# Reordered iteration plan: hidden-layer matmuls issued ahead of their GELUs, and explicit activation-table warm-ups on ScalarE

A Trainium2 kernel in raw Bass, reviewed for correctness before it was run.

## The reference

~~~python
import numpy as np
import jax
import jax.numpy as jnp
def _softmax(x, axis=-1):
    return jax.nn.softmax(x, axis=axis)
def _gelu(x):
    return jax.nn.gelu(x, approximate=True)
def _silu(x):
    return jax.nn.silu(x)
def _sigmoid(x):
    return jax.nn.sigmoid(x)
def _layernorm(x, axis=-1, eps=1e-05):
    m = jnp.mean(x, axis=axis, keepdims=True)
    v = jnp.var(x, axis=axis, keepdims=True)
    return (x - m) / jnp.sqrt(v + eps)
def _scatter_add(tgt, idx, src, axis=0):
    return tgt.at[idx].add(src)
def _segment_sum(src, seg, n):
    return jax.ops.segment_sum(src, seg, n)
kernel_name = 'mk_seq_postln_d1_jaxref_r4_1cc643'
def setup_inputs(seed: int=0):
    np.random.seed(seed)
    _w = jnp.asarray
    def _L0_attn_setup():
        import jax, jax.numpy as jnp
        import numpy as np
        B, T, C = (4, 512, 256)
        H = 16
        D = C // H
        key = jax.random.key(seed)
        k1, k2, k3, k4, k5 = jax.random.split(key, 5)
        s = 0.02
        return {'x': jax.random.normal(k1, (B, T, C), dtype=jnp.float32), 'Wqkv': jax.random.normal(k2, (C, 3 * C), dtype=jnp.float32) * s, 'bqkv': jnp.zeros((3 * C,), dtype=jnp.float32), 'Wout': jax.random.normal(k3, (C, C), dtype=jnp.float32) * s, 'bout': jnp.zeros((C,), dtype=jnp.float32)}
    _L0_attn_in = _L0_attn_setup()
    def _L0_ffn_setup():
        import jax, jax.numpy as jnp
        import numpy as np
        D_IN, D_HID = (256, 1024)
        def _ternary(key, shape):
            return jax.random.randint(key, shape, -1, 2).astype(jnp.float32)
        def _tlin(x, w, s):
            return jnp.einsum('bsi,oi->bso', x, w) * s
        key = jax.random.key(seed)
        ks = jax.random.split(key, 12)
        inv = lambda fan: 1.0 / np.sqrt(fan).astype(np.float32)
        return {'x': jax.random.normal(ks[0], (4, 512, D_IN), dtype=jnp.float32), 'w1_w': _ternary(ks[1], (D_HID, D_IN)), 'w1_s': jax.random.uniform(ks[2], (D_HID,), dtype=jnp.float32) * inv(D_IN), 'w2_w': _ternary(ks[3], (D_HID, D_IN)), 'w2_s': jax.random.uniform(ks[4], (D_HID,), dtype=jnp.float32) * inv(D_IN), 'h1_w': _ternary(ks[5], (D_HID, D_HID)), 'h1_s': jax.random.uniform(ks[6], (D_HID,), dtype=jnp.float32) * inv(D_HID), 'h2_w': _ternary(ks[7], (D_HID, D_HID)), 'h2_s': jax.random.uniform(ks[8], (D_HID,), dtype=jnp.float32) * inv(D_HID), 'w3_w': _ternary(ks[9], (D_IN, D_HID)), 'w3_s': jax.random.uniform(ks[10], (D_IN,), dtype=jnp.float32) * inv(D_HID)}
    _L0_ffn_in = _L0_ffn_setup()
    _d = {'L0_attn_x': _L0_attn_in['x'], 'L0_attn_Wqkv': _L0_attn_in['Wqkv'], 'L0_attn_bqkv': _L0_attn_in['bqkv'], 'L0_attn_Wout': _L0_attn_in['Wout'], 'L0_attn_bout': _L0_attn_in['bout'], 'L0_ffn_w1_w': _L0_ffn_in['w1_w'], 'L0_ffn_w1_s': _L0_ffn_in['w1_s'], 'L0_ffn_w2_w': _L0_ffn_in['w2_w'], 'L0_ffn_w2_s': _L0_ffn_in['w2_s'], 'L0_ffn_h1_w': _L0_ffn_in['h1_w'], 'L0_ffn_h1_s': _L0_ffn_in['h1_s'], 'L0_ffn_h2_w': _L0_ffn_in['h2_w'], 'L0_ffn_h2_s': _L0_ffn_in['h2_s'], 'L0_ffn_w3_w': _L0_ffn_in['w3_w'], 'L0_ffn_w3_s': _L0_ffn_in['w3_s']}
    _x0 = _d['L0_attn_x']
    _d['L0_attn_x'] = jax.random.normal(jax.random.fold_in(jax.random.key(seed), 1), (16, 512, 256), dtype=_x0.dtype)
    del _x0
    return _d
def reference(L0_attn_x, L0_attn_Wqkv, L0_attn_bqkv, L0_attn_Wout, L0_attn_bout, L0_ffn_w1_w, L0_ffn_w1_s, L0_ffn_w2_w, L0_ffn_w2_s, L0_ffn_h1_w, L0_ffn_h1_s, L0_ffn_h2_w, L0_ffn_h2_s, L0_ffn_w3_w, L0_ffn_w3_s):
    def _L0_attn_ref(x, Wqkv, bqkv, Wout, bout):
        import jax, jax.numpy as jnp
        import numpy as np
        B, T, C = (4, 512, 256)
        H = 16
        D = C // H
        b, t, c = x.shape
        scale = D ** (-0.5)
        qkv = x @ Wqkv + bqkv
        qkv = qkv.reshape(b, t, 3, H, D)
        q = qkv[:, :, 0].transpose(0, 2, 1, 3)
        k = qkv[:, :, 1].transpose(0, 2, 1, 3)
        v = qkv[:, :, 2].transpose(0, 2, 1, 3)
        att = jnp.einsum('bhqd,bhkd->bhqk', q, k) * scale
        causal = jnp.tril(jnp.ones((t, t), dtype=bool))
        att = jnp.where(causal, att, -jnp.inf)
        att = jax.nn.softmax(att, axis=-1)
        y = jnp.einsum('bhqk,bhkd->bhqd', att, v)
        y = y.transpose(0, 2, 1, 3).reshape(b, t, c)
        return y @ Wout + bout
    def _L0_ffn_ref(x, w1_w, w1_s, w2_w, w2_s, h1_w, h1_s, h2_w, h2_s, w3_w, w3_s):
        import jax, jax.numpy as jnp
        import numpy as np
        D_IN, D_HID = (256, 1024)
        def _ternary(key, shape):
            return jax.random.randint(key, shape, -1, 2).astype(jnp.float32)
        def _tlin(x, w, s):
            return jnp.einsum('bsi,oi->bso', x, w) * s
        h = jax.nn.silu(_tlin(x, w1_w, w1_s)) * _tlin(x, w2_w, w2_s)
        h = jax.nn.gelu(_tlin(h, h1_w, h1_s), approximate=False)
        h = jax.nn.gelu(_tlin(h, h2_w, h2_s), approximate=False)
        return _tlin(h, w3_w, w3_s)
    x = L0_attn_x
    x = _layernorm(x + _L0_attn_ref(x, L0_attn_Wqkv, L0_attn_bqkv, L0_attn_Wout, L0_attn_bout), axis=-1)
    x = _layernorm(x + _L0_ffn_ref(x, L0_ffn_w1_w, L0_ffn_w1_s, L0_ffn_w2_w, L0_ffn_w2_s, L0_ffn_h1_w, L0_ffn_h1_s, L0_ffn_h2_w, L0_ffn_h2_s, L0_ffn_w3_w, L0_ffn_w3_s), axis=-1)
    return x
_drawn_inputs = setup_inputs
def setup_inputs(seed=0):
    import zlib
    import numpy as np
    out = dict(_drawn_inputs(seed))
    spreads = {'L0_attn_bqkv': (0.0, 0.1), 'L0_attn_bout': (0.0, 0.1)}
    factors = {'L0_attn_Wqkv': 4.786,
     'L0_ffn_w1_w': 8.0,
     'L0_ffn_w1_s': 8.0,
     'L0_ffn_w2_w': 8.0,
     'L0_ffn_w2_s': 8.0,
     'L0_ffn_h1_w': 8.0,
     'L0_ffn_h1_s': 8.0,
     'L0_ffn_h2_w': 8.0,
     'L0_ffn_h2_s': 8.0,
     'L0_ffn_w3_w': 8.0,
     'L0_ffn_w3_s': 8.0}
    for name, (base, spread) in spreads.items():
        noise = np.random.default_rng([zlib.crc32(name.encode()), seed]).standard_normal(out[name].shape)
        drawn = base * np.exp(spread * noise) if base else spread * noise
        out[name] = jnp.asarray(drawn.astype(out[name].dtype))
    for name, factor in factors.items():
        out[name] = (out[name] * factor).astype(out[name].dtype)
    return out
~~~

## The kernel before

This version passed the check below.

Parts that the change does not touch are left out, as marked.

~~~python
from contextlib import ExitStack
import numpy as np
import concourse.bass as bass
from concourse import mybir
F32 = mybir.dt.float32
F32R = mybir.dt.float32r
BF16 = mybir.dt.bfloat16
I32 = mybir.dt.int32
ACT = mybir.ActivationFunctionType
ALU = mybir.AluOpType
AX_X = mybir.AxisListType.X
P = 128
B, T, C = 16, 512, 256
H = 16
D = C // H
HID = 1024
SCALE = float(D) ** -0.5
EPS = 1e-5
NEG = -3.0e38
LOW_CHUNK = 2048
LOW_BITS = 0xFFF
CB = C // P
KB = HID // P
TB = T // P
HALF = T // 2
G = 4
NG = H // G
PAIRS = G // 2
PARTS = 4
SROWS = PARTS * D
NM_ROWS = 32 + G
VW = D + 1
NP_BUF = 4
MISC = 3
def plan_iteration():
    steps = []
    def add(kind, off, *args):
        steps.append((kind, off, args))
    def exps(g, between):
        e = 0
        for kt in range(TB):
            for p in range(PAIRS):
                add("exp", 0, g, kt, p)
                steps.extend(between.get(e, []))
                e += 1
            if kt:
                add("pv", 0, g, kt - 1)
    def last_pv(g):
        add("pv", 0, g, TB - 1)
        add("o_out", 0, g)
        add("stack", 0 if g + 2 < NG else 1, (g + 2) % NG)
    def hidden(layer, off, half, after):
        for j in range(KB):
            add(layer, off, half, j)
            if "pv" in after.get(j, []):
                last_pv(after[j][1])
                steps.extend(after[j][2:])
            else:
                steps.extend(after.get(j, []))
            add("h_rest", off, layer, half, j)
    def maxes(off, g):
        return [("max", off, (g, t, p)) for t in reversed(range(TB)) for p in range(PAIRS)]
    def gated(off, half, at, others):
        between = {e: list(more) for e, more in others.items()}
        for e, n in at:
            between.setdefault(e, []).append(("gu", off, (half, n)))
            if n:
                between[e].append(("ffn_hi", off, (half, n - 1)))
        return between
    m = maxes(0, 1)
    add("y", -1, 0)
    exps(0, {0: [("y", -1, (1,))], 2: [("ln1_stats", -1, ())], 3: [("qk", 0, (3,))], 4: [m[0]], 5: [m[1]], 6: [m[2]]})
    hidden("h2", -2, 1, {0: ["pv", 0, m[3]], 1: [m[4]], 2: [m[5]], 3: [m[6], m[7]], 4: [("neg_max", 0, (1,))]})
    add("ffn_out", -2, 1)
    add("ln1", -1)
    add("ln2_stats", -2, 1)
    add("load_xT", 1)
    m = maxes(0, 2)
    steps.append(m[0])
    exps(1, gated(-1, 0, [(3, 0), (4, 1), (4, 2), (5, 3), (5, 4), (6, 5), (7, 6), (7, 7)],
                  {0: [m[1]], 1: [("x1_turn", -1, (0,))], 2: [("x1_turn", -1, (1,)), ("ln2", -2, (1,))]}))
    add("load_x", 0)
    steps.append(m[2])
    add("ffn_hi", -1, 0, KB - 1)
    last_pv(1)
    hidden("h1", -1, 0, {0: [m[3]], 1: [m[4]], 2: [m[5]], 3: [m[6], m[7]], 4: [("neg_max", 0, (2,))]})
    m = maxes(0, 3)
    add("qk", 1, 0)
    exps(2, {e + 2: [m[e]] for e in range(4)})
    hidden("h2", -1, 0, {0: ["pv", 2, m[4]], 1: [m[5]], 2: [m[6], m[7]], 3: [("neg_max", 0, (3,)), ("qk", 1, (1,))]})
    add("ffn_out", -1, 0)
    add("ln2_stats", -1, 0)
    m = maxes(1, 0)
    add("gu", -1, 1, 0)
    exps(3, gated(-1, 1, [(1, 1), (2, 2), (3, 3), (4, 4), (5, 5), (6, 6), (7, 7)], {3: [("ln2", -1, (0,))]}))
    steps.append(m[0])
    add("ffn_hi", -1, 1, KB - 1)
    last_pv(3)
    add("qk", 1, 2)
    hidden("h1", -1, 1, {0: [m[1], ("v", 1, (0,)), ("den", 0, ())], 1: [m[2], ("v", 1, (1,))],
                         2: [m[3], ("v", 1, (2,)), ("rec_save", 0, ())], 3: [m[4], ("v", 1, (3,)), ("rec_load", 0, ())],
                         4: [m[5], m[6], m[7]], 5: [("neg_max", 1, (0,))], 7: [("den_turn", 0, ())]})
    return steps
STEPS = plan_iteration()
BANKED = [s for s in STEPS if s[0] in
          ("qk", "v", "gu", "h1", "h2", "ffn_out", "y", "x1_turn", "neg_max")]
def ring_banks():
    at, banks = 0, {}
    for kind, off, args in STEPS:
        n = 2 if kind == "den_turn" else 1 if (kind, off, args) in BANKED else 0
        for m in range(n):
            key = (kind, off, args + (m,)) if kind == "den_turn" else (kind, off, args)
            banks[key] = at % MISC
            at += 1
    return banks
BANKS = ring_banks()
def steps_of(i):
    return [s for s in STEPS if i is None or 0 <= i + s[1] < B]
def over(nc, base, name, shape, dt):
    return nc.alloc_sbuf_tensor_at(name, shape, dt, offset=base)
def build(nc, x, xT, w_qk, w_v, w_out, w_ffn, cols_in, b_out, s3, out):
    with ExitStack() as ctx:
        def sb(name, shape, dt=F32):
            return ctx.enter_context(nc.sbuf_tensor(name, shape, dt))
        def psum(name, shape):
            return ctx.enter_context(nc.psum_tensor(name, shape, F32))
        def sem(name):
            return ctx.enter_context(nc.semaphore(name))
        def dram(name, shape):
            return nc.dram_tensor(name, shape, F32, kind="Internal").ap()
        W1 = sb("W1", [P, CB, HID], F32R)
        W2 = sb("W2", [P, CB, HID], F32R)
# ... lines 133 to 135 left out
        FFN = (W1, W2, H1, H2, W3)
# ... lines 137 to 144 left out
        low_at = nc.sbuf_base
        Xhi = sb("Xhi", [P, KB, HALF], F32R)
        low = over(nc, low_at, "low_bits", [P, LOW_CHUNK], I32)
        Xlo = sb("Xlo", [P, KB, HALF], F32R)
        Yhi = sb("Yhi", [P, KB, HALF], F32R)
        Ylo = sb("Ylo", [P, KB, HALF], F32R)
        x1Thi = sb("x1Thi", [P, CB, T], F32R)
        x1Tlo = sb("x1Tlo", [P, CB, T], F32R)
        full_g = sb("full_g", [P, 2, HALF])
        full_h = sb("full_h", [P, 2, HALF])
        xr = sb("xr", [P, TB, C])
        x1 = sb("x1", [P, TB, C])
        z = sb("z", [P, 2, C])
        probs = sb("probs", [P, NP_BUF, 2, T])
        c_at = nc.sbuf_base
        c_hi = sb("c_hi", [P, T], F32R)
        th = over(nc, c_at, "th", [P, 2, HALF], F32)
        c_lo = sb("c_lo", [P, T], F32R)
        xTs = sb("xTs", [P, CB, T])
        nm = sb("nm", [NM_ROWS, T], F32R)
        mask = sb("mask", [P, T], BF16)
        ident = sb("ident", [P, P])
        sel = sb("sel", [H, CB, P])
        b_tot = sb("b_tot", [P, C])
        s3b = sb("s3b", [P, C])
        cols = sb("cols", [P, 40])
        bqk_c, bv_c = cols[:, 0:NG], cols[:, 4:6]
        s1_c, s2_c, sh1_c, sh2_c = (cols[:, 8 * n:8 * n + 8] for n in (1, 2, 3, 4))
        mx = sb("mx", [P, TB, G])
        dn = sb("dn", [P, H * T // P])
        st1, mv1, rs1 = sb("st1", [P, TB, 6]), sb("mv1", [P, TB, 2]), sb("rs1", [P, TB])
        st2, mv2, rs2 = sb("st2", [P, 2, 6]), sb("mv2", [P, 2, 2]), sb("rs2", [P, 2])
        minus_half = sb("minus_half", [P, TB])
        lowmax = sb("lowmax", [P, 1])
        ones_c = sb("ones_c", [P, 1])
        flag = sb("flag", [1, 1], I32)
        pS = psum("pS", [P, 2, T])
        pM = psum("pM", [P, 2, T])
        pO = psum("pO", [P, T])
        ring = psum("ring", [P, MISC, T])
        raw = [dram(f"raw{n}", w.shape) for n, w in enumerate(w_ffn)]
        qk_d = dram("qk_d", [NG, P, PARTS, T])
        den_d = dram("den_d", [H, T])
        rec_d = dram("rec_d", [H, T])
        xT_in, x_in, params_in, raw_in, weights_in = map(sem, ("xT_in", "x_in", "params_in", "raw_in", "weights_in"))
        const_rows, osb_set = sem("const_rows"), sem("osb_set")
        qk_saved, nm_in, o_moved = map(sem, ("qk_saved", "nm_in", "o_moved"))
        stack_in = [sem("stack_in0"), sem("stack_in1")]
        den_in, rec_saved, rec_in, stored = map(sem, ("den_in", "rec_saved", "rec_in", "stored"))
        qk_ready, v_ready, e_ready, m_ready, pv_done = map(sem, ("qk_ready", "v_ready", "e_ready", "m_ready", "pv_done"))
        nt_ready, xt_ready, gu_ready, h_ready = map(sem, ("nt_ready", "xt_ready", "gu_ready", "h_ready"))
        f_ready, y_ready, r_ready = map(sem, ("f_ready", "y_ready", "r_ready"))
        qk_hi, exp_done, tanh_done, x_hi, h_full = map(sem, ("qk_hi", "exp_done", "tanh_done", "x_hi", "h_full"))
        o_out, nm_hi_done, x1_hi, v_copied = map(sem, ("o_out", "nm_hi_done", "x1_hi", "v_copied"))
        qk_lo, m_done, nm_lo_done, gated, ffn_full, h_lo = map(sem, ("qk_lo", "m_done", "nm_lo_done", "gated", "ffn_full", "h_lo"))
        x1_lo, rc_done, o_norm, ln1, ln2 = map(sem, ("x1_lo", "rc_done", "o_norm", "ln1", "ln2"))
        mask_done, x_lo, xr_ready, ln1_pow, ln2_pow = map(sem, ("mask_done", "x_lo", "xr_ready", "ln1_pow", "ln2_pow"))
        consts, setup_v, setup_t, passed = map(sem, ("consts", "setup_v", "setup_t", "passed"))
        LN1, LN2 = 7, 12
        N_PARAMS = 6
        SAVES = 16 * 5
        N_CONSTS = 9
        def need(eng, s, n):
            if not (isinstance(n, int) and n <= 0):
                eng.wait_ge(s, n)
        def held(eng):
            eng.sem_inc(passed, 1)
        def pipeline(eng, body):
            for i in (-1, 0, 1, 2):
                body(i, steps_of(i))
            with eng.Fori(3, B - 1) as i:
                body(i, steps_of(None))
            for i in (B - 1, B, B + 1):
                body(i, steps_of(i))
        def e_of(g, kt, p):
            return (g * TB + kt) * PAIRS + p
        HEADS = NG * TB * G
        def u_of(kind, half, j):
            return (2 * half + (kind == "h2")) * KB + j
        def e_cols(kt):
            return T - kt * P
        def m_cols(t):
            return (t + 1) * P
        block = ctx.enter_context(nc.Block())
        @block.sync
        def _(sp):
            sp.dma_start(Wqk[:], w_qk.rearrange("(c p) g n -> p c g n", p=P)).then_inc(params_in, 16)
            sp.dma_start(cols[:], cols_in).then_inc(params_in, 16)
            sp.dma_start(xTs[:], xT[0].rearrange("(c p) t -> p c t", p=P)).then_inc(xT_in, 16)
            sp.wait_ge(osb_set, 2)
# ... lines 235 to 239 left out
            sp.dma_start(s3b[:], s3.rearrange("(a n) -> a n", a=1).broadcast_to([P, C])).then_inc(params_in, 16)
            def move(i, steps):
                for kind, off, a in steps:
                    b = i + off
                    if kind == "load_xT" and not (isinstance(b, int) and b == 0):
                        sp.wait_ge(qk_ready, b * NG)
                        held(sp)
                        sp.dma_start(xTs[:], xT[bass.ds(b, 1)].rearrange("a (c p) t -> p (a c) t", p=P)).then_inc(xT_in, 16)
                    elif kind == "load_x":
                        if isinstance(b, int) and b == 0:
                            sp.wait_ge(raw_in, 16 * len(FFN))
                            for w, r in zip(FFN, raw):
                                sp.dma_start(w[:].bitcast(F32), r.rearrange("(k p) n -> p k n", p=P)).then_inc(weights_in, 16)
                        need(sp, ln1, b * LN1)
                        held(sp)
                        sp.dma_start(xr[:], x[bass.ds(b, 1)].rearrange("a (t p) c -> p (a t) c", p=P)).then_inc(x_in, 16)
                    elif kind == "qk":
                        g, = a
                        sp.wait_ge(qk_lo, b * NG + g + 1)
                        for part, src, rows in ((0, c_hi, slice(0, P)), (1, c_hi, slice(0, G * D)), (1, c_lo, slice(G * D, P)),
                                                (2, c_lo, slice(0, G * D)), (2, c_hi, slice(G * D, P))):
                            sp.dma_start(qk_d[g, rows, part], src[rows].bitcast(F32)).then_inc(qk_saved, 16)
                    elif kind == "stack":
                        g, = a
                        slot = g % 2
                        sp.wait_ge(qk_saved, (b * NG + g + 1) * SAVES)
                        held(sp)
                        need(sp, e_ready, b * HEADS + (g - 1) * TB * G)
                        if g < 2 and isinstance(b, int) and b == 0:
                            sp.wait_ge(const_rows, 16 * NG)
                        held(sp)
                        for dst, qk in ((Qs, 0), (Ks, 1)):
                            rows = qk_d[g, qk * G * D:(qk + 1) * G * D].rearrange("(p s d) r n -> (s d r) p n", p=PAIRS, s=2)
                            sp.dma_start(dst[:, slot].bitcast(F32), rows).then_inc(stack_in[slot], 16)
                    elif kind == "neg_max":
                        g, = a
                        sp.wait_ge(nm_lo_done, b * NG + g + 1)
# ... lines 277 to 280 left out
                    elif kind == "o_out":
# ... lines 282 to 284 left out
                        if g == 0:
                            need(sp, y_ready, b * 2)
                        held(sp)
                        for j in range(G):
                            at = 64 * (g % 2) + D * j
                            sp.dma_start(Oc[at:at + D, g // 2], Osb[32 * j:32 * j + D]).then_inc(o_moved, 16)
                        sp.dma_start(den_d[g * G:(g + 1) * G], Osb[D:P:32, :]).then_inc(o_moved, 16)
                    elif kind == "den":
                        sp.wait_ge(o_moved, (b + 1) * (NG * 80))
                        sp.dma_start(dn[:], den_d.rearrange("h (c n) -> (h c) n", n=H * T // P)).then_inc(den_in, 16)
                    elif kind == "rec_save":
                        sp.wait_ge(rc_done, b + 1)
                        sp.dma_start(rec_d.rearrange("h (c n) -> (h c) n", n=H * T // P), dn[:]).then_inc(rec_saved, 16)
                    elif kind == "rec_load":
                        sp.wait_ge(rec_saved, (b + 1) * 16)
                        sp.dma_start(Osb[0:H], rec_d).then_inc(rec_in, 16)
                    elif kind == "ln2":
                        half, = a
                        sp.wait_ge(ln2, b * LN2 + 6 * half + 6)
                        held(sp)
                        sp.dma_start(out[bass.ds(b, 1)].rearrange("a (t p) c -> p (a t) c", p=P)[:, 2 * half:2 * half + 2],
# ... lines 306 to 314 left out
        def _(pool):
            nc.gpsimd.memset(ident[:], 0.0).then_inc(consts, 1)
            nc.gpsimd.memset(mask[:], 0.0).then_inc(consts, 1)
            nc.gpsimd.memset(sel[:], 1.0).then_inc(consts, 1)
            nc.gpsimd.memset(minus_half[:], -0.5).then_inc(consts, 1)
            nc.gpsimd.memset(ones_c[:], 1.0).then_inc(consts, 1)
            nc.gpsimd.memset(Vo[:], 1.0).then_inc(consts, 1)
            pool.wait_ge(consts, 6)
            nc.gpsimd.affine_select(out=ident[:], in_=ident[:], compare_op=ALU.not_equal, fill=1.0, base=0,
                                    pattern=[[-1, P]], channel_multiplier=1).then_inc(consts, 1)
            tri = mask[:, T - P:T]
            nc.gpsimd.affine_select(out=tri, in_=tri, compare_op=ALU.is_ge, fill=NEG, base=0,
                                    pattern=[[-1, P]], channel_multiplier=1).then_inc(consts, 1)
            heads = sel[:].rearrange("h c (e d) -> h (c e) d", d=D)
            nc.gpsimd.affine_select(out=heads, in_=heads, compare_op=ALU.is_equal, fill=0.0, base=0,
                                    pattern=[[-1, H], [0, D]], channel_multiplier=1).then_inc(consts, 1)
            def work(i, steps):
                for kind, off, a in steps:
                    b = i + off
                    if kind == "exp":
                        g, kt, p = a
                        e = e_of(g, kt, p)
                        pool.wait_ge(exp_done, b * HEADS + 2 * e + 2)
                        held(pool)
                        tri_p = probs[:, e % NP_BUF, :, 0:P]
                        nc.gpsimd.affine_select(out=tri_p, in_=tri_p, compare_op=ALU.is_ge, fill=0.0, base=0,
                                                pattern=[[0, 2], [1, P]], channel_multiplier=-1).then_inc(mask_done, 1)
                    elif kind == "ffn_hi":
                        half, j = a
                        pool.wait_ge(x_hi, b * (2 * KB) + half * KB + j + 1)
                        nc.gpsimd.tensor_tensor(Xlo[:, j], full_g[:, j % 2], Xhi[:, j].bitcast(F32),
                                                ALU.subtract).then_inc(x_lo, 1)
                    elif kind == "load_x":
                        if isinstance(b, int) and b == 0:
                            pool.wait_ge(setup_v, 4)
                        pool.wait_ge(x_in, (b + 1) * 16)
                        for t in range(TB):
                            add_b = nc.gpsimd.tensor_tensor(xr[:, t], xr[:, t], b_tot[:], ALU.add)
                        add_b.then_inc(xr_ready, 1)
                    elif kind == "ln1_stats":
                        pool.wait_ge(ln1, b * LN1 + 6)
                        nc.gpsimd.tensor_tensor(rs1[:], rs1[:], minus_half[:], ALU.pow).then_inc(ln1_pow, 1)
                    elif kind == "ln2":
                        half, = a
                        pool.wait_ge(ln2, b * LN2 + 6 * half + 5)
                        nc.gpsimd.tensor_tensor(rs2[:], rs2[:], minus_half[:, 0:2], ALU.pow).then_inc(ln2_pow, 1)
            pipeline(pool, work)
        @block.scalar
        def _(act):
            act.wait_ge(params_in, 16 * N_PARAMS)
            for w, r in zip(w_ffn, raw):
                act.dma_start(r, w).then_inc(raw_in, 16)
            def work(i, steps):
                for kind, off, a in steps:
                    b = i + off
                    if kind == "exp":
                        g, kt, p = a
                        e, n = e_of(g, kt, p), e_cols(kt)
                        need(act, pv_done, b * (NG * TB) + g * TB + kt - 1)
                        for s in range(2):
                            act.wait_ge(e_ready, b * HEADS + 2 * e + s + 1)
                            nc.scalar.activation(probs[:, e % NP_BUF, s, 0:n], pS[:, s, 0:n], ACT.Exp,
                                                 scale=SCALE).then_inc(exp_done, 1)
                    elif kind == "neg_max":
                        g, = a
                        act.wait_ge(nt_ready, b * NG + g + 1)
                        need(act, nm_in, (b * NG + g) * 64)
                        nc.scalar.activation(nm[:], ring[0:NM_ROWS, BANKS[kind, off, a]], ACT.Identity,
                                             scale=-1.0).then_inc(nm_hi_done, 1)
                    elif kind == "qk":
                        g, = a
                        act.wait_ge(qk_ready, b * NG + g + 1)
                        need(act, qk_saved, (b * NG + g) * SAVES)
                        need(act, ffn_full, (b - 2) * (2 * KB) + KB if g < 2 else (b - 1) * (2 * KB))
                        nc.scalar.activation(c_hi[:], ring[:, BANKS[kind, off, a]], ACT.Identity,
                                             bias=bqk_c[:, g:g + 1]).then_inc(qk_hi, 1)
                    elif kind == "v":
                        kt, = a
                        act.wait_ge(v_ready, b * TB + kt + 1)
                        need(act, pv_done, b * (NG * TB))
                        if isinstance(b, int) and b == 0:
                            act.wait_ge(consts, N_CONSTS)
                        nc.scalar.activation(
                            Vo[:, kt, :, 0:D], ring[:, BANKS[kind, off, a], 0:C].rearrange("p (h d) -> p h d", d=D),
                            ACT.Copy).then_inc(v_copied, 1)
                    elif kind == "o_out":
                        g, = a
                        act.wait_ge(pv_done, b * (NG * TB) + (g + 1) * TB)
                        need(act, o_moved, (b * NG + g) * 80)
                        if g == 0:
                            need(act, r_ready, b * CB)
                        nc.scalar.activation(Osb[:], pO[:], ACT.Copy).then_inc(o_out, 1)
                    elif kind == "x1_turn":
                        c, = a
                        act.wait_ge(xt_ready, b * CB + c + 1)
                        need(act, gu_ready, b * (2 * KB))
                        nc.scalar.activation(x1Thi[:, c], ring[:, BANKS[kind, off, a]], ACT.Copy).then_inc(x1_hi, 1)
                    elif kind == "gu":
                        half, j = a
                        n = half * KB + j
                        act.wait_ge(gu_ready, b * (2 * KB) + n + 1)
                        need(act, ffn_full, b * (2 * KB) + n - 1)
                        if j == 0:
                            groups = (b + 2) * NG + 2 * half
                            act.wait_ge(qk_saved, (min(groups, B * NG) if isinstance(b, int) else groups) * SAVES)
                        nc.scalar.activation(th[:, j % 2], ring[:, BANKS[kind, off, a], 0:HALF], ACT.Tanh,
                                             scale=s1_c[:, j:j + 1]).then_inc(tanh_done, 1)
                    elif kind == "ffn_hi":
                        half, j = a
                        act.wait_ge(ffn_full, b * (2 * KB) + half * KB + j + 1)
                        need(act, f_ready, b * 2 + half)
                        nc.scalar.activation(Xhi[:, j], full_g[:, j % 2], ACT.Copy).then_inc(x_hi, 1)
                    elif kind in ("h1", "h2"):
                        half, j = a
                        u = u_of(kind, half, j)
                        act.wait_ge(h_ready, b * 32 + u + 1)
                        need(act, h_lo, b * 32 + u - 1)
                        src = ring[:, BANKS[kind, off, a], 0:HALF]
                        if kind == "h1":
                            hi, sc = Yhi[:, j], sh1_c[:, j:j + 1]
                        else:
                            hi, sc = Xhi[:, j], sh2_c[:, j:j + 1]
                        nc.scalar.activation(hi, src, ACT.Gelu, scale=sc)
                        nc.scalar.activation(full_h[:, u % 2], src, ACT.Gelu, scale=sc).then_inc(h_full, 1)
            pipeline(act, work)
        @block.vector
        def _(dve):
            nc.vector.memset(Osb[0:G * D], 0.0).then_inc(osb_set, 1)
            nc.vector.memset(Osb[G * D:P], 1.0).then_inc(osb_set, 1)
            nc.vector.memset(pO[:], 0.0)
            nc.vector.memset(ring[:], 0.0).then_inc(setup_v, 1)
            dve.wait_ge(params_in, 16 * N_PARAMS)
            dve.wait_ge(consts, N_CONSTS)
            nc.vector.tensor_scalar(s1_c, s1_c, 0.5, None, ALU.mult).then_inc(setup_v, 1)
            for c in range(CB):
                spread = nc.vector.tensor_scalar(full_g[:, c, 0:P], ident[:], 0.0, bv_c[:, c:c + 1], ALU.mult, ALU.add)
            spread.then_inc(setup_v, 1)
            dve.wait_ge(setup_v, 3)
            nc.vector.tensor_tensor(s2_c, s2_c, s1_c, ALU.mult)
            dve.wait_ge(setup_t, 1)
            nc.vector.tensor_tensor(b_tot[:], pM[:, 0, 0:C], b_tot[:], ALU.add).then_inc(setup_v, 1)
            def weight_bits():
                nc.vector.memset(low[:], 0).then_inc(setup_v, 1)
                dve.wait_ge(setup_v, 5)
                dve.wait_ge(weights_in, 16 * len(FFN))
                done = 5
                for w in FFN:
                    words = w[:].bitcast(I32).rearrange("p k n -> p (k n)")
# ... lines 463 to 470 left out
                nc.vector.tensor_copy(flag[:], pM[0:1, 0, 0:1]).then_inc(setup_v, 1)
            def work(i, steps):
                for kind, off, a in steps:
                    b = i + off
                    if kind == "max":
                        g, t, p = a
                        n = m_cols(t)
                        nth = b * HEADS + (g * TB + TB - 1 - t) * G + 2 * p
                        need(dve, nt_ready, b * NG + g)
                        for s in range(2):
                            dve.wait_ge(m_ready, nth + s + 1)
                            held(dve)
                            nc.vector.tensor_tensor_reduce(
                                pM[:, s, 0:n], pM[:, s, 0:n], mask[:, T - n:T], 1.0, NEG, ALU.add, ALU.max,
                                mx[:, t, 2 * p + s:2 * p + s + 1]).then_inc(m_done, 1)
                    elif kind == "neg_max":
                        g, = a
                        dve.wait_ge(nm_hi_done, b * NG + g + 1)
                        nc.vector.scalar_tensor_tensor(
                            out=nm[32:NM_ROWS], in0=ring[32:NM_ROWS, BANKS[kind, off, a]], scalar=-1.0,
                            in1=nm[32:NM_ROWS].bitcast(F32),
                            op0=ALU.mult, op1=ALU.subtract).then_inc(nm_lo_done, 1)
                    elif kind == "qk":
                        g, = a
                        dve.wait_ge(qk_hi, b * NG + g + 1)
                        nc.vector.scalar_tensor_tensor(
                            out=c_lo[:], in0=ring[:, BANKS[kind, off, a]], scalar=bqk_c[:, g:g + 1],
                            in1=c_hi[:].bitcast(F32), op0=ALU.add, op1=ALU.subtract).then_inc(qk_lo, 1)
                    elif kind == "x1_turn":
                        c, = a
                        dve.wait_ge(x1_hi, b * CB + c + 1)
                        nc.vector.tensor_tensor(x1Tlo[:, c], ring[:, BANKS[kind, off, a]], x1Thi[:, c].bitcast(F32),
                                                ALU.subtract).then_inc(x1_lo, 1)
                    elif kind == "gu":
                        half, j = a
                        n = b * (2 * KB) + half * KB + j
                        gate, up = (ring[:, BANKS[kind, off, a], m * HALF:(m + 1) * HALF] for m in range(2))
                        dve.wait_ge(tanh_done, n + 1)
                        nc.vector.scalar_tensor_tensor(out=th[:, j % 2], in0=th[:, j % 2], scalar=1.0, in1=up,
                                                       op0=ALU.add, op1=ALU.mult).then_inc(gated, 1)
                        dve.wait_ge(gated, n + 1)
                        need(dve, x_lo, n - 1)
                        nc.vector.scalar_tensor_tensor(out=full_g[:, j % 2], in0=gate,
                                                       scalar=s2_c[:, j:j + 1], in1=th[:, j % 2],
                                                       op0=ALU.mult, op1=ALU.mult).then_inc(ffn_full, 1)
                    elif kind == "h_rest":
                        layer, half, j = a
                        u = u_of(layer, half, j)
                        dve.wait_ge(h_full, b * 32 + u + 1)
                        hi, lo = (Yhi[:, j], Ylo[:, j]) if layer == "h1" else (Xhi[:, j], Xlo[:, j])
                        nc.vector.tensor_tensor(lo, full_h[:, u % 2], hi.bitcast(F32), ALU.subtract).then_inc(h_lo, 1)
                    elif kind == "rec_save":
                        dve.wait_ge(den_in, (b + 1) * 16)
                        need(dve, rec_saved, b * 16)
                        nc.vector.reciprocal(dn[:], dn[:]).then_inc(rc_done, 1)
                    elif kind == "den_turn":
                        for m in range(CB):
                            dve.wait_ge(r_ready, b * CB + m + 1)
                            nc.vector.tensor_tensor(Oc[:, m], Oc[:, m], ring[:, BANKS[kind, off, (m,)]],
                                                    ALU.mult).then_inc(o_norm, 1)
                    elif kind == "y":
# ... lines 532 to 535 left out
                        nc.vector.tensor_tensor(rows, ring[:, BANKS[kind, off, a]].rearrange("p (t c) -> p t c", c=C),
                                                rows, ALU.add).then_inc(ln1, 1)
                        dve.wait_ge(ln1, b * LN1 + 2 * half + 1)
                        for t in (2 * half, 2 * half + 1):
                            st = nc.vector.bn_stats(st1[:, t], xr[:, t])
                        st.then_inc(ln1, 1)
                    elif kind == "ln1_stats":
                        dve.wait_ge(ln1, b * LN1 + 4)
                        held(dve)
                        for t in range(TB):
                            mv = nc.vector.bn_aggr(mv1[:, t], st1[:, t])
                        mv.then_inc(ln1, 1)
                        dve.wait_ge(ln1, b * LN1 + 5)
                        nc.vector.tensor_scalar(rs1[:], mv1[:, :, 1], EPS, None, ALU.add).then_inc(ln1, 1)
                    elif kind == "ln1":
                        dve.wait_ge(ln1_pow, b + 1)
                        need(dve, xt_ready, b * CB)
                        need(dve, ln2, (b - 1) * LN2 + 8)
                        for t in range(TB):
                            row = nc.vector.tensor_scalar(x1[:, t], xr[:, t], mv1[:, t, 0:1], rs1[:, t:t + 1],
                                                          ALU.subtract, ALU.mult)
                        row.then_inc(ln1, 1)
                    elif kind == "ffn_out":
                        half, = a
# ... lines 560 to 562 left out
                        for t in range(2):
                            scaled = nc.vector.tensor_tensor(z[:, t], ring[:, BANKS[kind, off, a], t * C:(t + 1) * C],
                                                             s3b[:], ALU.mult)
                        scaled.then_inc(ln2, 1)
                        dve.wait_ge(ln2, at + 1)
                        nc.vector.tensor_tensor(z[:], z[:], x1[:, 2 * half:2 * half + 2], ALU.add).then_inc(ln2, 1)
                    elif kind == "ln2_stats":
                        half, = a
                        at = b * LN2 + 6 * half
                        dve.wait_ge(ln2, at + 2)
                        for t in range(2):
                            st = nc.vector.bn_stats(st2[:, t], z[:, t])
                        st.then_inc(ln2, 1)
                        dve.wait_ge(ln2, at + 3)
                        held(dve)
                        for t in range(2):
                            mv = nc.vector.bn_aggr(mv2[:, t], st2[:, t])
                        mv.then_inc(ln2, 1)
                        dve.wait_ge(ln2, at + 4)
                        nc.vector.tensor_scalar(rs2[:], mv2[:, :, 1], EPS, None, ALU.add).then_inc(ln2, 1)
                    elif kind == "ln2":
                        half, = a
                        dve.wait_ge(ln2_pow, b * 2 + half + 1)
                        for t in range(2):
                            row = nc.vector.tensor_scalar(z[:, t], z[:, t], mv2[:, t, 0:1], rs2[:, t:t + 1],
                                                          ALU.subtract, ALU.mult)
                        row.then_inc(ln2, 1)
            for i in (-1, 0, 1, 2):
                work(i, steps_of(i))
# ... lines 592 to 598 left out
        def _(pe):
            RELEASE = {
# ... lines 601 to 610 left out
            }
            def iteration(i, steps, taken, general):
                def bank(kind, off, a):
                    n = BANKS[kind, off, a]
# ... lines 615 to 619 left out
                    return ring[:, n]
                def parts(w, act):
                    return (w.bitcast(F32), act.bitcast(F32)) if general else (w, act)
                for kind, off, a in steps:
# ... lines 624 to 698 left out
                    elif kind == "x1_turn":
                        c, = a
                        pe.wait_ge(ln1, (b + 1) * LN1)
                        to = bank(kind, off, a)
                        for t in range(TB):
# ... lines 704 to 763 left out
            pe.wait_ge(setup_v, 5 + chunks + 1)
            nc.tensor.matmul(pM[0:1, 0, 0:1], lowmax[:], ones_c[:], start=True, stop=True).then_inc(setup_t, 1)
            pe.wait_ge(setup_v, 5 + chunks + 2)
            has_low_bits = pe.value_load(flag[0:1, 0:1], min_val=0, max_val=1 << 20)
# ... lines 768 to 771 left out
def kernel(**inputs):
# ... lines 773 to 797 left out
    args = {n: nc.dram_tensor(f"in_{n}", v.shape, F32, kind="ExternalInput").ap() for n, v in arrays.items()}
    out = nc.dram_tensor("out_0", (B, T, C), F32, kind="ExternalOutput").ap()
# ... lines 800 to 804 left out
~~~

## The change

The plan splits each hidden-layer step into a matmul step (`h1`/`h2`) and a ScalarE step (`h_act`). Two `h2` matmuls can then run on TensorE while the softmax exponentials are still going, and ScalarE still runs its Exp work and its GELU work in separate blocks. A `table` step at each boundary runs a one-element activation so that the table switch happens early, off the critical path. Maxima, layer-norm statistics, stores and the last `pv` of each group are moved to fill the gaps.

~~~diff
--- before.py
+++ after.py
@@ -48,17 +48,21 @@
     def last_pv(g):
         add("pv", 0, g, TB - 1)
         add("o_out", 0, g)
         add("stack", 0 if g + 2 < NG else 1, (g + 2) % NG)
-    def hidden(layer, off, half, after):
+    def hidden(layer, off, half, g, early, after):
         for j in range(KB):
-            add(layer, off, half, j)
-            if "pv" in after.get(j, []):
-                last_pv(after[j][1])
-                steps.extend(after[j][2:])
-            else:
+            if j >= early:
+                add(layer, off, half, j)
+            if j == early:
+                last_pv(g)
+                for k in range(early):
+                    add("h_act", off, layer, half, k)
+                    add("h_rest", off, layer, half, k)
+            if j >= early:
+                add("h_act", off, layer, half, j)
                 steps.extend(after.get(j, []))
-            add("h_rest", off, layer, half, j)
+                add("h_rest", off, layer, half, j)
     def maxes(off, g):
         return [("max", off, (g, t, p)) for t in reversed(range(TB)) for p in range(PAIRS)]
     def gated(off, half, at, others):
         between = {e: list(more) for e, more in others.items()}
@@ -67,40 +71,48 @@
             if n:
                 between[e].append(("ffn_hi", off, (half, n - 1)))
         return between
     m = maxes(0, 1)
+    add("table", 0, "Exp", 0)
     add("y", -1, 0)
-    exps(0, {0: [("y", -1, (1,))], 2: [("ln1_stats", -1, ())], 3: [("qk", 0, (3,))], 4: [m[0]], 5: [m[1]], 6: [m[2]]})
-    hidden("h2", -2, 1, {0: ["pv", 0, m[3]], 1: [m[4]], 2: [m[5]], 3: [m[6], m[7]], 4: [("neg_max", 0, (1,))]})
+    exps(0, {0: [("y", -1, (1,))], 1: [("qk", 0, (3,))], 2: [("ln1_stats", -1, ()), m[0]], 3: [("h2", -2, (1, 0))],
+             4: [m[1]], 5: [("h2", -2, (1, 1))], 6: [m[2]]})
+    add("table", 0, "Gelu", 1)
+    hidden("h2", -2, 1, 0, 2, {2: [m[3]], 3: [m[4]], 4: [m[5]], 5: [m[6], m[7]], 6: [("neg_max", 0, (1,))]})
+    add("table", 0, "Exp", 2)
     add("ffn_out", -2, 1)
-    add("ln1", -1)
-    add("ln2_stats", -2, 1)
-    add("load_xT", 1)
     m = maxes(0, 2)
     steps.append(m[0])
-    exps(1, gated(-1, 0, [(3, 0), (4, 1), (4, 2), (5, 3), (5, 4), (6, 5), (7, 6), (7, 7)],
-                  {0: [m[1]], 1: [("x1_turn", -1, (0,))], 2: [("x1_turn", -1, (1,)), ("ln2", -2, (1,))]}))
+    add("ln1", -1)
+    add("load_xT", 1)
+    exps(1, gated(-1, 0, [(3, 0), (4, 1), (4, 2), (5, 3), (5, 4), (6, 5), (6, 6), (7, 7)],
+                  {1: [("x1_turn", -1, (0,))], 2: [m[1], ("x1_turn", -1, (1,))], 5: [("ln2_stats", -2, (1,))]}))
     add("load_x", 0)
+    add("table", 0, "Gelu", 3)
     steps.append(m[2])
     add("ffn_hi", -1, 0, KB - 1)
-    last_pv(1)
-    hidden("h1", -1, 0, {0: [m[3]], 1: [m[4]], 2: [m[5]], 3: [m[6], m[7]], 4: [("neg_max", 0, (2,))]})
+    add("ln2", -2, 1)
+    hidden("h1", -1, 0, 1, 0, {0: [m[3]], 1: [m[4]], 2: [m[5]], 3: [m[6], m[7]], 4: [("neg_max", 0, (2,))]})
     m = maxes(0, 3)
+    add("table", 0, "Exp", 4)
     add("qk", 1, 0)
-    exps(2, {e + 2: [m[e]] for e in range(4)})
-    hidden("h2", -1, 0, {0: ["pv", 2, m[4]], 1: [m[5]], 2: [m[6], m[7]], 3: [("neg_max", 0, (3,)), ("qk", 1, (1,))]})
+    exps(2, {0: [("h2", -1, (0, 0))], 1: [m[0]], 2: [m[1]], 3: [("h2", -1, (0, 1))], 4: [m[2]], 6: [m[3]]})
+    add("table", 0, "Gelu", 5)
+    hidden("h2", -1, 0, 2, 2, {2: [m[4]], 3: [m[5]], 4: [m[6], m[7]], 5: [("neg_max", 0, (3,))], 6: [("qk", 1, (1,))]})
+    add("table", 0, "Exp", 6)
     add("ffn_out", -1, 0)
-    add("ln2_stats", -1, 0)
     m = maxes(1, 0)
     add("gu", -1, 1, 0)
-    exps(3, gated(-1, 1, [(1, 1), (2, 2), (3, 3), (4, 4), (5, 5), (6, 6), (7, 7)], {3: [("ln2", -1, (0,))]}))
-    steps.append(m[0])
+    exps(3, gated(-1, 1, [(0, 1), (2, 2), (3, 3), (4, 4), (5, 5), (6, 6), (6, 7)],
+                  {1: [m[0]], 2: [("ln2_stats", -1, (0,))], 5: [("ln2", -1, (0,))]}))
+    add("table", 0, "Gelu", 7)
+    steps.append(m[1])
     add("ffn_hi", -1, 1, KB - 1)
-    last_pv(3)
     add("qk", 1, 2)
-    hidden("h1", -1, 1, {0: [m[1], ("v", 1, (0,)), ("den", 0, ())], 1: [m[2], ("v", 1, (1,))],
-                         2: [m[3], ("v", 1, (2,)), ("rec_save", 0, ())], 3: [m[4], ("v", 1, (3,)), ("rec_load", 0, ())],
-                         4: [m[5], m[6], m[7]], 5: [("neg_max", 1, (0,))], 7: [("den_turn", 0, ())]})
+    hidden("h1", -1, 1, 3, 0, {0: [m[2], ("v", 1, (0,)), ("den", 0, ())], 1: [m[3], ("v", 1, (1,))],
+                               2: [m[4], ("v", 1, (2,)), ("rec_save", 0, ())],
+                               3: [m[5], ("v", 1, (3,)), ("rec_load", 0, ())],
+                               4: [m[6], m[7]], 5: [("neg_max", 1, (0,))], 6: [("den_turn", 0, ())]})
     return steps
 STEPS = plan_iteration()
 BANKED = [s for s in STEPS if s[0] in
           ("qk", "v", "gu", "h1", "h2", "ffn_out", "y", "x1_turn", "neg_max")]
@@ -176,8 +188,9 @@
         st2, mv2, rs2 = sb("st2", [P, 2, 6]), sb("mv2", [P, 2, 2]), sb("rs2", [P, 2])
         minus_half = sb("minus_half", [P, TB])
         lowmax = sb("lowmax", [P, 1])
         ones_c = sb("ones_c", [P, 1])
+        loaded = sb("loaded", [1, 1])
         flag = sb("flag", [1, 1], I32)
         pS = psum("pS", [P, 2, T])
         pM = psum("pM", [P, 2, T])
         pO = psum("pO", [P, T])
@@ -199,9 +212,11 @@
         qk_lo, m_done, nm_lo_done, gated, ffn_full, h_lo = map(sem, ("qk_lo", "m_done", "nm_lo_done", "gated", "ffn_full", "h_lo"))
         x1_lo, rc_done, o_norm, ln1, ln2 = map(sem, ("x1_lo", "rc_done", "o_norm", "ln1", "ln2"))
         mask_done, x_lo, xr_ready, ln1_pow, ln2_pow = map(sem, ("mask_done", "x_lo", "xr_ready", "ln1_pow", "ln2_pow"))
         consts, setup_v, setup_t, passed = map(sem, ("consts", "setup_v", "setup_t", "passed"))
+        tables = sem("tables")
         LN1, LN2 = 7, 12
+        TABLES = sum(kind == "table" for kind, _, _ in STEPS)
         N_PARAMS = 6
         SAVES = 16 * 5
         N_CONSTS = 9
         def need(eng, s, n):
@@ -360,8 +375,9 @@
                         nc.gpsimd.tensor_tensor(rs2[:], rs2[:], minus_half[:, 0:2], ALU.pow).then_inc(ln2_pow, 1)
             pipeline(pool, work)
         @block.scalar
         def _(act):
+            act.wait_ge(consts, 5)
             act.wait_ge(params_in, 16 * N_PARAMS)
             for w, r in zip(w_ffn, raw):
                 act.dma_start(r, w).then_inc(raw_in, 16)
             def work(i, steps):
@@ -423,14 +439,19 @@
                         half, j = a
                         act.wait_ge(ffn_full, b * (2 * KB) + half * KB + j + 1)
                         need(act, f_ready, b * 2 + half)
                         nc.scalar.activation(Xhi[:, j], full_g[:, j % 2], ACT.Copy).then_inc(x_hi, 1)
-                    elif kind in ("h1", "h2"):
-                        half, j = a
+                    elif kind == "table":
+                        name, n = a
+                        need(act, tables, b * TABLES + n)
+                        nc.scalar.activation(loaded[:], ones_c[0:1],
+                                             ACT.Exp if name == "Exp" else ACT.Gelu).then_inc(tables, 1)
+                    elif kind == "h_act":
+                        kind, half, j = a
                         u = u_of(kind, half, j)
                         act.wait_ge(h_ready, b * 32 + u + 1)
                         need(act, h_lo, b * 32 + u - 1)
-                        src = ring[:, BANKS[kind, off, a], 0:HALF]
+                        src = ring[:, BANKS[kind, off, (half, j)], 0:HALF]
                         if kind == "h1":
                             hi, sc = Yhi[:, j], sh1_c[:, j:j + 1]
                         else:
                             hi, sc = Xhi[:, j], sh2_c[:, j:j + 1]
~~~

## The check

The check is the build for the chip, then a run in the instruction-level simulator with its race detector on. The run must end, and the outputs must be finite and agree with the reference within bounds. The ways it can end:

A. it passes
B. a data race: two accesses to the same memory (SBUF, PSUM or DRAM) that nothing orders, a PSUM bank conflict among them
C. a semaphore race: a wait that different increments can meet, or an increment or clear that is not ordered with a wait and can change what the wait sees
D. deadlock or hang: instructions wait on each other for ever, whether the build finds the cycle, the simulator stops, or the run times out
E. NaN or inf turns up in an output or on the way
F. wrong values: finite, but they differ from the reference by more than the check allows
G. a read of memory that was never written or still holds another tile's data, or an access out of bounds
H. the build refuses the kernel: no space, an operand or instruction that the hardware rules do not allow, or a check of the builder such as low-precision accumulation
I. the chip stops the program with an error

## The review, before the run

**Ring banks (most at risk).** `h2` 0 and 1 now hold banks until `h_act`, which comes after the exps and `o_out`.
- One iteration has 68 claims. They run y 0–1, qk(3) 2, early h2 3–4, h2(2) 5, h2(3) 6, and so on.
- Claim 3 reuses the bank of y(0), claim 4 that of y(1), and claim 5 that of qk(3). All three are released by earlier steps.
- Claim 6 needs h2(0). Its `h_act` is emitted at `j == early`, before h2(3).
- The second early pair is 33–34. They follow h1(6) and h1(7), and 35 follows qk(1,0). Claim 36 needs 33, already activated.
- No other banked step falls between an early matmul and its `h_act` except h2(1) and h2(2), so three banks suffice.
- 68 mod 3 is 2, so the wrap matters. Claim 0 follows 66 (den_turn 1), claim 1 follows 67 (h1 7), and claim 2 follows 65 (den_turn 0). All are released in order if `taken` tracks by bank, as its signature suggests.

**h counters.** `h_ready`, `h_full` and `h_lo` still advance in `u` order: h_act/h_rest 0, 1, then 2 onward. `need(act, h_lo, b * 32 + u - 1)` always names an earlier step, so the two `full_h` slots are safe. Early `h2` reads Y after the last h1 `h_rest`. Xhi is overwritten only after `h_ready`, by which time the h1 matmuls have finished.

**`last_pv(3)` after qk(1,2) and h1(0).**
- `v` and `den` still follow it, so `need(act, pv_done, b * (NG * TB))` can be met and Vo is safe.
- SP now issues the qk(2) saves before stack(1) waits on `qk_saved`. ScalarE's `need(act, qk_saved, (b * NG + g) * SAVES)` for g=2 already required all qk(1) saves. That orders them through `qk_hi` and `qk_lo`, so no later increment can stand in. stack(2) behind qk(3) was already this shape.

**c_hi / th overlay.** qk(1,0) and qk(1,1) stay between the two gu halves. qk(1,2) stays after half 1 and qk(3) before the next half 0. The `ffn_full` and `groups` counts still fit.

**Max, stack and neg_max.** Each group's eight maxima keep their order and precede its neg_max. The max moved into `exps(3)` uses slot 0, loaded by the stack in `last_pv(2)`. stack(1) waits for all of group 3's scores.

**Layer norm.** Each half keeps ffn_out, ln2_stats, ln2. At ln1 the `ln2` count is (b-1)*12+8, which ffn_out of half 1 supplies. z is stored before the next ffn_out. Pool and DVE both reach ln2 after its statistics. `rs2` is guarded by `ln2_pow`.

**gu / ffn_hi.** ffn_hi(n-2) still precedes gu(n), so `need(dve, x_lo, n - 1)` is reachable. All eight units appear per half.

**Table steps.** TABLES is 8 and n runs 0–7 for b = 0..15. Each write to `loaded` waits for the previous one. `ones_c` is the fifth Pool memset, matching `act.wait_ge(consts, 5)`; Pool's increments arrive in order.

**Deadlock.** Every visible wait in a step names the setup, an earlier step of the plan, or earlier work of the same step. In the tail iterations off-range steps drop out uniformly.

**Space.** The visible tensors, with sizes inferred for the omitted ones, come to about 212,440 bytes per partition. The Trainium skill's SBUF page gives about 208 KiB usable (212,992 bytes). Four more bytes fit, even padded to 32.

**Numerics.** Operands and operations are unchanged; `loaded` is never read.

**Least trust.** The omitted TensorE code: `RELEASE`, the body of `bank`, and how `taken` is carried into `Fori`. It must be driven by plan order and not by the old positions of den_turn and h1(7). Second is the tight SBUF, and two waits now stand before ScalarE's first DMA.

Chances: A 83%, B 4%, C 3%, D 4%, E 0.5%, F 1.5%, G 1%, H 2.5%, I 0.5%.

Forecast: A

## The result

The version passed the check.

## An earlier try

An earlier version of this change failed with a data race:

~~~text
RaceCondition: Single-core race (core 0)
WRITE(loaded) without proper synchronization with prior op WRITE(loaded) which is Activation instruction #32, but this WRITE is only synchronized with Activation instructions through #31.
Prior Instruction I-1656 : ACT Activation out=[dt.float32@loaded_set:[[1, 1], [1, 1]]] in=[dt.float32@ones_c_set:[[1, 1], [1, 1]], 0, 1, 0] func=ActivationFunctionType.Gelu 
Current Instruction I-1662 : ACT Activation out=[dt.float32@loaded_set:[[1, 1], [1, 1]]] in=[dt.float32@ones_c_set:[[1, 1], [1, 1]], 0, 1, 0] func=ActivationFunctionType.Exp 
~~~

From that version to this one:

~~~diff
--- before.py
+++ after.py
@@ -66,51 +66,51 @@
         return [("max", off, (g, t, p)) for t in reversed(range(TB)) for p in range(PAIRS)]
     def gated(off, half, at, others):
         between = {e: list(more) for e, more in others.items()}
         for e, n in at:
             between.setdefault(e, []).append(("gu", off, (half, n)))
             if n:
                 between[e].append(("ffn_hi", off, (half, n - 1)))
         return between
     m = maxes(0, 1)
-    add("table", 0, "Exp")
+    add("table", 0, "Exp", 0)
     add("y", -1, 0)
     exps(0, {0: [("y", -1, (1,))], 1: [("qk", 0, (3,))], 2: [("ln1_stats", -1, ()), m[0]], 3: [("h2", -2, (1, 0))],
              4: [m[1]], 5: [("h2", -2, (1, 1))], 6: [m[2]]})
-    add("table", 0, "Gelu")
+    add("table", 0, "Gelu", 1)
     hidden("h2", -2, 1, 0, 2, {2: [m[3]], 3: [m[4]], 4: [m[5]], 5: [m[6], m[7]], 6: [("neg_max", 0, (1,))]})
-    add("table", 0, "Exp")
+    add("table", 0, "Exp", 2)
     add("ffn_out", -2, 1)
     m = maxes(0, 2)
     steps.append(m[0])
     add("ln1", -1)
     add("load_xT", 1)
     exps(1, gated(-1, 0, [(3, 0), (4, 1), (4, 2), (5, 3), (5, 4), (6, 5), (6, 6), (7, 7)],
                   {1: [("x1_turn", -1, (0,))], 2: [m[1], ("x1_turn", -1, (1,))], 5: [("ln2_stats", -2, (1,))]}))
     add("load_x", 0)
-    add("table", 0, "Gelu")
+    add("table", 0, "Gelu", 3)
     steps.append(m[2])
     add("ffn_hi", -1, 0, KB - 1)
     add("ln2", -2, 1)
     hidden("h1", -1, 0, 1, 0, {0: [m[3]], 1: [m[4]], 2: [m[5]], 3: [m[6], m[7]], 4: [("neg_max", 0, (2,))]})
     m = maxes(0, 3)
-    add("table", 0, "Exp")
+    add("table", 0, "Exp", 4)
     add("qk", 1, 0)
     exps(2, {0: [("h2", -1, (0, 0))], 1: [m[0]], 2: [m[1]], 3: [("h2", -1, (0, 1))], 4: [m[2]], 6: [m[3]]})
-    add("table", 0, "Gelu")
+    add("table", 0, "Gelu", 5)
     hidden("h2", -1, 0, 2, 2, {2: [m[4]], 3: [m[5]], 4: [m[6], m[7]], 5: [("neg_max", 0, (3,))], 6: [("qk", 1, (1,))]})
-    add("table", 0, "Exp")
+    add("table", 0, "Exp", 6)
     add("ffn_out", -1, 0)
     m = maxes(1, 0)
     add("gu", -1, 1, 0)
     exps(3, gated(-1, 1, [(0, 1), (2, 2), (3, 3), (4, 4), (5, 5), (6, 6), (6, 7)],
                   {1: [m[0]], 2: [("ln2_stats", -1, (0,))], 5: [("ln2", -1, (0,))]}))
-    add("table", 0, "Gelu")
+    add("table", 0, "Gelu", 7)
     steps.append(m[1])
     add("ffn_hi", -1, 1, KB - 1)
     add("qk", 1, 2)
     hidden("h1", -1, 1, 3, 0, {0: [m[2], ("v", 1, (0,)), ("den", 0, ())], 1: [m[3], ("v", 1, (1,))],
                                2: [m[4], ("v", 1, (2,)), ("rec_save", 0, ())],
                                3: [m[5], ("v", 1, (3,)), ("rec_load", 0, ())],
                                4: [m[6], m[7]], 5: [("neg_max", 1, (0,))], 6: [("den_turn", 0, ())]})
     return steps
 STEPS = plan_iteration()
@@ -207,19 +207,21 @@
         qk_ready, v_ready, e_ready, m_ready, pv_done = map(sem, ("qk_ready", "v_ready", "e_ready", "m_ready", "pv_done"))
         nt_ready, xt_ready, gu_ready, h_ready = map(sem, ("nt_ready", "xt_ready", "gu_ready", "h_ready"))
         f_ready, y_ready, r_ready = map(sem, ("f_ready", "y_ready", "r_ready"))
         qk_hi, exp_done, tanh_done, x_hi, h_full = map(sem, ("qk_hi", "exp_done", "tanh_done", "x_hi", "h_full"))
         o_out, nm_hi_done, x1_hi, v_copied = map(sem, ("o_out", "nm_hi_done", "x1_hi", "v_copied"))
         qk_lo, m_done, nm_lo_done, gated, ffn_full, h_lo = map(sem, ("qk_lo", "m_done", "nm_lo_done", "gated", "ffn_full", "h_lo"))
         x1_lo, rc_done, o_norm, ln1, ln2 = map(sem, ("x1_lo", "rc_done", "o_norm", "ln1", "ln2"))
         mask_done, x_lo, xr_ready, ln1_pow, ln2_pow = map(sem, ("mask_done", "x_lo", "xr_ready", "ln1_pow", "ln2_pow"))
         consts, setup_v, setup_t, passed = map(sem, ("consts", "setup_v", "setup_t", "passed"))
+        tables = sem("tables")
         LN1, LN2 = 7, 12
+        TABLES = sum(kind == "table" for kind, _, _ in STEPS)
         N_PARAMS = 6
         SAVES = 16 * 5
         N_CONSTS = 9
         def need(eng, s, n):
             if not (isinstance(n, int) and n <= 0):
                 eng.wait_ge(s, n)
         def held(eng):
             eng.sem_inc(passed, 1)
         def pipeline(eng, body):
@@ -433,19 +435,22 @@
                             act.wait_ge(qk_saved, (min(groups, B * NG) if isinstance(b, int) else groups) * SAVES)
                         nc.scalar.activation(th[:, j % 2], ring[:, BANKS[kind, off, a], 0:HALF], ACT.Tanh,
                                              scale=s1_c[:, j:j + 1]).then_inc(tanh_done, 1)
                     elif kind == "ffn_hi":
                         half, j = a
                         act.wait_ge(ffn_full, b * (2 * KB) + half * KB + j + 1)
                         need(act, f_ready, b * 2 + half)
                         nc.scalar.activation(Xhi[:, j], full_g[:, j % 2], ACT.Copy).then_inc(x_hi, 1)
                     elif kind == "table":
-                        nc.scalar.activation(loaded[:], ones_c[0:1], ACT.Exp if a[0] == "Exp" else ACT.Gelu)
+                        name, n = a
+                        need(act, tables, b * TABLES + n)
+                        nc.scalar.activation(loaded[:], ones_c[0:1],
+                                             ACT.Exp if name == "Exp" else ACT.Gelu).then_inc(tables, 1)
                     elif kind == "h_act":
                         kind, half, j = a
                         u = u_of(kind, half, j)
                         act.wait_ge(h_ready, b * 32 + u + 1)
                         need(act, h_lo, b * 32 + u - 1)
                         src = ring[:, BANKS[kind, off, (half, j)], 0:HALF]
                         if kind == "h1":
                             hi, sc = Yhi[:, j], sh1_c[:, j:j + 1]
                         else:
~~~

## Which parts matter

Each of these was run through the same check:

- the change without its part at lines 364 to 364 (from `act.wait_ge(params_in, 16 * N_PARAMS)`) of the kernel before: passed the check
- the change without its part at lines 427 to 432 (from `elif kind in ("h1", "h2"):`) of the kernel before: passed the check

## Why

**The scratch cell `loaded`.** This is the one guard that a run shows to be needed.
- The earlier try issued the `table` activation with no increment and no wait, and the detector stopped on two writes of `loaded`: Gelu I-1656, then Exp I-1662.
- Both run on ScalarE. Program order on one engine did not count as ordering.
- This version adds `need(act, tables, b * TABLES + n)` and `.then_inc(tables, 1)`. With eight steps per trip, write number k, counted from 0, waits for k completions. Only these steps raise `tables`.

**Where the earlier pair sits.** A count places it in trip i=0.
- Before I-1656, ScalarE issues 5 DMAs. Trip i=-1 then gives 3 `qk`, 4 `v` and 1 `neg_max`. Trip i=0 adds one Exp table step, 16 exps and 1 `qk`, so the first Gelu table step is number 32, the number in the message.
- The `h2` work there has offset -2 and drops out. Only `o_out` (one wait, one activation) and `neg_max` (two waits, one activation) stand between, which makes the next table step I-1662.
- `o_out` waits on `pv_done`, which covers the last exp, number 31. Nothing covers the Gelu.
- The numbering rule is inferred from these two matches.
- In trips with live hidden work, `need(act, h_lo, b * 32 + u - 1)` would cover the Gelu (not run). The thin first trips are what expose it.

A `TABLES` of 7 would leave each write of trip 1 waiting for one write too few, and the race could return where no other wait covers the last one. A value too large would leave ScalarE waiting for itself. Neither was run.

**`ones_c`.** `act.wait_ge(consts, 5)` is not what makes this pass, because the change without it passed too. The code shows why. Table steps first run at i=0, and in trip i=-1 the `v` steps have b=0 and already execute `act.wait_ge(consts, N_CONSTS)`.

**Deferred GELUs.** Without the part that adds the `table` and `h_act` branches, ScalarE ignores both kinds and runs each GELU at its `h1` or `h2` step. That passed. Neither the deferral nor the warm-ups are needed for correct results, and the `tables` chain guards only the write the change itself adds.

**Ring banks.** Each iteration claims 68 banks modulo 3.
- The early `h2` pair takes claims 3 and 4, and h2(2) takes claim 5.
- h2(3), claim 6, reuses the bank of h2(0), whose `h_act` is emitted at `j == early`, before it.
- With `early` at 3 and h2(2) also issued among the exps, TensorE would reach h2(3) before the last `pv`. It would wait for the GELU of h2(0). On ScalarE that GELU lies behind `o_out`, which waits for that `pv`. That would be a deadlock (not run; the release table is left out).

**`qk_saved`.** SP now issues the saves of qk(1,2) before stack(1) waits.
- The Trainium skill's "DMA: Bandwidth & Descriptors" says DMAs in flight on one semaphore can fill each other's counts.
- ScalarE's `need(act, qk_saved, (b * NG + g) * SAVES)` holds c_hi for g=2 until all saves of g=1 have landed. SP's `sp.wait_ge(qk_lo, b * NG + g + 1)` therefore keeps the newer saves behind them.

**`x1` and `z`.** `ln1` precedes `ln2_stats` of the older item, as it did before the change; the gap is now wider. `need(dve, ln2, (b - 1) * LN2 + 8)` asks for the second increment of `ffn_out` half 1, after which x1 is no longer read for that item.

**Not settled.** No run isolates the bank order, the moved `last_pv(3)` or the moved layer-norm steps. The pass shows only that together they hold, with the TensorE code left out.

## On a chip

The pass leaves open whether the warm-ups move the activation-table loads and save any time: the Trainium skill's "ScalarE activation tables" page says the compiler back end places those loads itself, and no timing is shown. The accuracy of the chip's own Gelu and Exp tables in this kernel is likewise not shown.

## The review in hindsight

The forecast was right. Two steps carried it. One was the bank count, with claim 6 needing h2(0), "Its `h_act` is emitted at `j == early`, before h2(3)". The other was the table chain, "n runs 0–7 for b = 0..15. Each write to `loaded` waits for the previous one." The earlier try shows that this ordering was necessary, since without it the same plan raced.

The `qk_saved` step was also sound: it named the line on ScalarE that keeps a later save from standing in for an earlier one.

One gap is real but small. For `ones_c` the review rested on `act.wait_ge(consts, 5)` alone. The change passed without that line. Tracing trip i=-1 would have shown it: the `v` steps there have b=0 and wait for `consts` at `N_CONSTS` before any table step runs.

The review said that off-range steps drop out uniformly in the tail iterations, but raised this only for deadlock. The same fact matters for races: it is why trip i=0 of the earlier try had nothing between two table steps that ordered them.

## What to carry to other kernels

A dummy instruction whose result nobody reads still writes memory. Off TensorE, repeated writes to one scratch cell need a wait or an explicit drain between them even on a single engine, as the race on `loaded` showed for ScalarE. When ordering comes only from waits that other steps happen to make, check the first trips of a software pipeline, where those steps drop out. When a change adds a guard, look for an earlier wait on the same engine that already covers it before crediting the new one.
